# A change to a kernel

A Trainium2 kernel in Tile. Each change is traced through the code before it is run; then its result is given, and at the end why.

## The inputs

From the reference program:

~~~python
kernel_name = 'mk_adaln_d2_jaxref_r8_c41b63'
~~~

The reference program's inputs, by name, type and shape:

~~~text
L0_attn_x: float32 [8, 512, 128]
L0_attn_Wq: float32 [128, 128]
L0_attn_bq: float32 [128]
L0_attn_Aq: float32 [8, 128]
L0_attn_Bq: float32 [128, 8]
L0_attn_Wk: float32 [128, 128]
L0_attn_bk: float32 [128]
L0_attn_Ak: float32 [8, 128]
L0_attn_Bk: float32 [128, 8]
L0_attn_Wv: float32 [128, 128]
L0_attn_bv: float32 [128]
L0_attn_Av: float32 [8, 128]
L0_attn_Bv: float32 [128, 8]
L0_attn_Wo: float32 [128, 128]
L0_attn_bo: float32 [128]
L0_attn_Ao: float32 [8, 128]
L0_attn_Bo: float32 [128, 8]
L0_ffn_w_router: float32 [8, 128]
L0_ffn_W1: float32 [8, 512, 128]
L0_ffn_b1: float32 [8, 512]
L0_ffn_W2: float32 [8, 128, 512]
L0_ffn_b2: float32 [8, 128]
L0_ffn_Ws1: float32 [512, 128]
L0_ffn_bs1: float32 [512]
L0_ffn_Ws2: float32 [128, 512]
L0_ffn_bs2: float32 [128]
L0_c: float32 [8, 128]
L0_wmod: float32 [128, 768]
L1_attn_conv_w: float32 [128, 1, 4]
L1_attn_conv_b: float32 [128]
L1_attn_Win: float32 [128, 80]
L1_attn_b_in: float32 [80]
L1_attn_Wout: float32 [16, 128]
L1_attn_b_out: float32 [128]
L1_attn_A_log: float32 [16]
L1_ffn_dw_kernel: float32 [128, 1, 3]
L1_ffn_dw_bias: float32 [128]
L1_ffn_pw_w: float32 [128, 128]
L1_ffn_pw_b: float32 [128]
L1_ffn_router_w: float32 [8, 128]
L1_ffn_router_b: float32 [8]
L1_ffn_expert_w: float32 [8, 128, 128]
L1_ffn_expert_b: float32 [8, 128]
L1_ffn_out_w: float32 [128, 128]
L1_ffn_out_b: float32 [128]
L1_ffn_norm_w: float32 [128]
L1_ffn_ff_down_w: float32 [32, 128]
L1_ffn_ff_down_b: float32 [32]
L1_ffn_ff_up_w: float32 [128, 32]
L1_ffn_ff_up_b: float32 [128]
L1_c: float32 [8, 128]
L1_wmod: float32 [128, 768]
~~~

## The kernel

This version passes the check below. Parts that the changes do not touch are left out, as marked.

~~~python
import math
from contextlib import ExitStack
import concourse.bass as bass
import concourse.tile as tile
from concourse import mybir
from concourse.masks import make_identity
from concourse._compat import with_exitstack
from concourse.bass import IndirectOffsetOnAxis
FP = mybir.dt.float32
I32 = mybir.dt.int32
U32 = mybir.dt.uint32
AF = mybir.ActivationFunctionType
# ... lines 13 to 15 left out
B, S, D = 8, 512, 128
P = 128
NC4 = S // P
NT = B * NC4
NE, NF = 8, 4
# ... lines 21 to 25 left out
BLK = 256
PB = (6, 2)
PC = tuple(n * NC4 for n in PB)
CAP = tuple(n * S for n in PB)
NBLK = tuple(2 * n * S // BLK + NE - 1 for n in PB)
# ... lines 31 to 69 left out
):
    nc = tc.nc
    pin = tc.keep_in_program_order
    V, A, G, Q = (InOrder(e, pin) for e in (nc.vector, nc.scalar, nc.gpsimd, nc.sync))
# ... lines 74 to 80 left out
    xs = [ct([P, NC4, D], f"x{b}") for b in range(B)]
# ... lines 82 to 118 left out
    ones = ct([P, P], "ones")
    V.memset(ones, 1.0)
    before = ct([P, P], "before")
    V.tensor_tensor_scan(before, ones, ident, 0.0, ALU.mult, ALU.add)
    V.tensor_sub(before, before, ident)
    count = ct([P, NBLK[0]], "count")
    V.tensor_tensor_scan(count, ones[:, 0 : NBLK[0]], ones[:, 0 : NBLK[0]], 0.0, ALU.mult, ALU.add)
# ... lines 126 to 146 left out
    mod0 = ct([P, 6, B], "mod0")
    mod1 = ct([P, 6, B], "mod1")
    ga_rows = ct([P, B, D], "ga_rows")
    gab_rows = ct([P, B, D], "gab_rows")
    sb_rows = ct([P, B, D], "sb_rows")
    cb_rows = ct([P, B, D], "cb_rows")
# ... lines 153 to 159 left out
    def modulate(dst, pt, mod, ks, kc, b):
        A.activation(
# ... lines 162 to 164 left out
            bias=mod[:, ks, b : b + 1],
            scale=mod[:, kc, b : b + 1],
        )
    def folded(out, src):
# ... lines 169 to 172 left out
        while n > 1:
# ... lines 174 to 179 left out
            cut = (slice(None),) * (1 + len(lead))
            G.tensor_tensor(dst, src[cut + (slice(0, n),)], src[cut + (slice(n, 2 * n),)], ALU.add)
# ... lines 182 to 200 left out
    def root_begin(r, var, eps, scale=None, on=None):
        on = on or V
        v = stat.tile([P, NC4], FP, tag="var4", name="var4", bufs=8)
        if scale is None:
            on.tensor_scalar(v, var, eps, None, ALU.add)
        else:
            on.tensor_scalar(v, var, scale, eps, ALU.mult, ALU.add)
        G.tensor_tensor(r, v, mhalf, ALU.pow)
        return v
    def root_end(r, v, on=None):
        on = on or V
# ... lines 212 to 224 left out
    g_rows = [dram.tile([NE, S], FP, tag=f"g_rows{b}", name=f"g_rows{b}") for b in range(B)]
    m_rows = [dram.tile([B, D], FP, tag=f"m_rows{k}", name=f"m_rows{k}") for k in range(5)]
    h_chan = [dram.tile([P, S], FP, tag=f"h_chan{b}", name=f"h_chan{b}") for b in range(B)]
# ... lines 228 to 230 left out
    STEPS = 4 * 4 * B
# ... lines 232 to 235 left out
    with tc.tile_pool(name="at", bufs=2) as at, tc.tile_pool(name="sc", bufs=4, space=PSUM) as psc, tc.tile_pool(
        name="mx", bufs=2, space=PSUM
    ) as pmx:
# ... lines 239 to 250 left out
        def flat(ps):
            return ps.rearrange("p c t -> p (c t)")
# ... lines 253 to 255 left out
        A.dma_start(out=wq_sb, in_=wqkvo.rearrange("p n d -> p (n d)"))
        lora_sb = [early([8, S], f"lora{i}") for i in range(2)]
        for i in range(2):
            A.dma_start(out=lora_sb[i], in_=lora[:, 4 * i : 4 * i + 4, :].rearrange("r n d -> r (n d)"))
# ... lines 260 to 269 left out
        for b in range(3, B):
            load_x(b)
        load_later()
        def silu_c():
            A.activation(sc_t, col("c0", 0, 16), AF.Silu)
# ... lines 275 to 289 left out
        def clamp(mod, scale):
            for k in (2, 5):
                g = mod[:, k, :]
                mag = stat.tile([P, B], FP, tag="mag", name="mag")
# ... lines 294 to 297 left out
            if scale is not None:
                V.tensor_scalar(mod[:, 5, :], mod[:, 5, :], scale, None, ALU.mult)
        def low_rank():
            pl = bank("plr")
            for n in range(4):
                q = slice(n * D, (n + 1) * D)
# ... lines 304 to 308 left out
        gab = ct([P, B], "gab")
# ... lines 310 to 314 left out
        def mod_rows(src, dst, b0):
# ... lines 316 to 322 left out
            A.copy(dst[:, b0 : b0 + 4, :], pg)
# ... lines 324 to 328 left out
        def load_root(b, step=None):
# ... lines 330 to 332 left out
            if step != 0:
                root_end(r, batch.pop("root"), on=V if b == 0 else G)
        def keep_busy(n):
            ps = bank("idle")
            for _ in range(n):
                pin(T.matmul(ps[:, 0, :], lhsT=ident, rhs=ident, start=True, stop=True))
        def load_batch(b, step):
# ... lines 340 to 349 left out
            else:
                xh = batch[b].pop("xh")
# ... lines 352 to 357 left out
        def project_batch(b, step):
            d = batch[b]
            if step == 0:
                d["ps"] = ps = pair("pqk")
                for n in range(2):
                    pin(T.matmul(ps[:, n, :], lhsT=wqk[:, n, :], rhs=d["ht"], start=True, stop=True))
                d["q"] = ate.tile([P, S], FP, tag="qf", name="qf", bufs=2)
                A.activation(d["q"], ps[:, 0, :], AF.Identity, bias=bqs, scale=QSCALE)
            else:
                d["k"] = ate.tile([P, S], FP, tag="kf", name="kf", bufs=2)
                A.activation(d["k"], d.pop("ps")[:, 1, :], AF.Identity, bias=col("bk"))
        def values(b):
            ht = batch[b]["ht"]
            ps = bank("pv")
            for c in range(NC4):
                pin(
                    T.matmul(
                        ps[:, c, :], lhsT=ht[:, c * P : (c + 1) * P], rhs=wqk[:, 2, :], start=True, stop=True
                    )
                )
            A.copy(
                vaugs[b % 2].rearrange("p c h r -> p (c h) r")[:, :, 0:HD],
                flat(ps).rearrange("p (c d) -> p c d", d=HD),
# ... lines 381 to 414 left out
        def scores(t, half):
# ... lines 416 to 418 left out
            for i in range(2):
                j = 2 * half + i
                r = 32 * j
                ps = flat(bank("ps"))
                pin(
                    T.matmul(
                        ps, lhsT=kt[r : r + 32, kc * P : (kc + 1) * P], rhs=qt[r : r + 32, :], start=True, stop=True
                    )
                )
                out.append((j, ps))
            return out
        def exps(t, found):
            for j, ps in found:
                es = ate.tile([P, S], FP, tag="es", name="es", bufs=ES)
                A.activation(es, ps, AF.Exp)
                es_of[t, j] = es
        def weigh(g, qc):
            b, m = g // 4, g % 4
            q = slice(P * qc, P * qc + P)
            ps = bank("av")
            for kc in range(NC4):
                for j in range(4):
                    pin(
                        T.matmul(
                            ps[32 * j : 32 * j + 32, 0, :],
# ... lines 444 to 451 left out
            A.copy(part_of[g][:, qc, :], ps[:, 0, :])
        def normalise(g):
            b, m = g // 4, g % 4
            part = part_of.pop(g)
# ... lines 456 to 465 left out
        def channels_back(b):
# ... lines 467 to 471 left out
            A.copy(ot, flat(pt))
            wo = at.tile([P, D], FP, tag="wo", name="wo")
            G.tensor_tensor(wo, wqk[:, 3, :], ga_rows[:, b, :], ALU.mult)
            batch[b]["ot"], batch[b]["wo"] = ot, wo
        def out_proj(b):
            d = batch.pop(b)
            py = bank("py")
            for c in range(NC4):
                pin(T.matmul(py[:, c, :], lhsT=d["ot"][:, c * P : (c + 1) * P], rhs=d["wo"], start=True, stop=True))
            V.tensor_add(xs[b], xs[b], py)
# ... lines 482 to 485 left out
        after = {}
        def at_slot(s, do):
            after.setdefault(s, []).append(do)
        for g in range(4 * B):
# ... lines 490 to 504 left out
        for i, (src, dst) in enumerate(rows):
            for b0 in range(0, B, 4):
                at_slot(-8 + i + b0, lambda src=src, dst=dst, b0=b0: mod_rows(src, dst, b0))
        for b in range(B):
# ... lines 509 to 515 left out
            for i, s in enumerate((-30, -27 if b else -2, -24)):
# ... lines 517 to 525 left out
        for h in range(2):
            def kept(shape, name, kind=FP):
                return kp.tile(shape, kind, tag=f"{name}{h}", name=f"{name}{h}")
            half[h] = {
# ... lines 530 to 535 left out
                "next": kept([P, NE], "next"),
                "shift": kept([P, NE], "shift"),
                "of": kept([P, NBLK[h]], "of", I32),
                "row0": kept([P, NBLK[h]], "row0", I32),
                "bias": kept([P, NBLK[h], NF], "bias"),
                "tok": {},
            }
            V.tensor_scalar(half[h]["next"], count[:, 0:NE], float(CAP[h]), None, ALU.mult)
            G.memset(half[h]["gate"][:, :, NE : NE + 1], 1.0)
        chosen = {}
        def tokens(b, step):
# ... lines 547 to 553 left out
            elif step <= NC4:
# ... lines 555 to 557 left out
                A.activation(
# ... lines 559 to 561 left out
                    bias=chosen["nm"][:, c : c + 1],
                    scale=rs2[:, b * NC4 + c : b * NC4 + c + 1],
# ... lines 564 to 568 left out
        def turn(b):
# ... lines 570 to 574 left out
            A.copy(hf, flat(pt))
            Q.dma_start(out=h_chan[b], in_=hf)
            half[home(b)[0]]["hf"] = hf
        def route(b):
            h, j = home(b)
            hh, i4 = half[h], slice(NC4 * j, NC4 * j + NC4)
            pl = bank("pl")
            for c in range(NC4):
                pin(
                    T.matmul(
                        pl[:, c, 0:NE], lhsT=hh["hf"][:, c * P : (c + 1) * P], rhs=wrout_sb[:, 0, :], start=True, stop=True
                    )
                )
            A.copy(hh["probs"][:, i4, :], pl[:, :, 0:NE])
        def choose(b, step):
            h, j = home(b)
            hh, i4 = half[h], slice(NC4 * j, NC4 * j + NC4)
            pr = hh["probs"][:, i4, :]
# ... lines 593 to 596 left out
            elif step == 1:
                A.activation(pr, pr, AF.Exp)
# ... lines 599 to 605 left out
            else:
                rk = chosen.pop("rk")
                sel = chosen[b] = fr.tile([P, NC4, NE], FP, tag="sel", name="sel")
                V.tensor_scalar(sel, rk, 2.0, None, ALU.is_lt)
                which = hh["which"][:, :, i4, :]
                for k in range(2):
                    V.tensor_scalar(which[:, k, :, :], rk, float(k), None, ALU.is_equal)
                G.tensor_tensor(hh["gate"][:, i4, 0:NE], sel, pr, ALU.mult)
                tmp = fr.tile([P, 2, NC4, NE], FP, tag="tmp", name="tmp")
                G.tensor_tensor(tmp, which, pr.unsqueeze(1).to_broadcast([P, 2, NC4, NE]), ALU.mult)
                folded(hh["gates"][:, :, i4], tmp)
        def place(b, step):
            h, j = home(b)
            hh, i4 = half[h], slice(NC4 * j, NC4 * j + NC4)
            if step == 0:
                sel = chosen[b]
                ps = bank("pcount")
                counts = [ps[:, k, 0 : NC4 * NE] for k in range(2)]
                for m, dst in zip((before, ones), counts):
                    pin(T.matmul(dst, lhsT=m, rhs=sel.rearrange("p c e -> p (c e)"), start=True, stop=True))
                cnt = fr.tile([P, 2, NC4 * NE], FP, tag="cnt", name="cnt")
                A.copy(cnt, ps[:, 0:2, 0 : NC4 * NE])
                chosen["cnt"] = cnt
            elif step == 1:
                cnt = chosen.pop("cnt")
                ahead, tot = (cnt[:, k, :].rearrange("p (c e) -> p e c", e=NE) for k in range(2))
                nxt = hh["next"]
# ... lines 633 to 636 left out
            else:
                inc = chosen.pop("inc")
                tmp = fr.tile([P, 2, NC4, NE], FP, tag="tmp", name="tmp")
                at_e = inc.rearrange("p e c -> p c e").unsqueeze(1).to_broadcast([P, 2, NC4, NE])
                G.tensor_tensor(tmp, hh["which"][:, :, i4, :], at_e, ALU.mult)
                folded(hh["xrows"][:, :, i4], tmp)
                ux = chosen["ux", b] = fr.tile([P, 2, NC4], U32, tag="ux", name="ux")
                G.tensor_copy(ux, hh["xrows"][:, :, i4])
# ... lines 645 to 657 left out
        def table(h, step):
            hh, n, j = half[h], NBLK[h], CAP[h] // BLK
# ... lines 660 to 662 left out
            if step == 0:
                own = stat.tile([P, NE], FP, tag="own", name="own")
                V.scalar_tensor_tensor(own, count[:, 0:NE], -float(CAP[h]), hh["next"], ALU.mult, ALU.add)
# ... lines 666 to 682 left out
                V.scalar_tensor_tensor(hh["shift"], count[:, 0:NE], -float(CAP[h]), ahead, ALU.mult, ALU.add)
                blocks["ends"] = ends
            elif step == 1:
                cmb = blocks["cmb"] = tt(n * NE, "cmb").rearrange("p (n e) -> p n e", e=NE)
                V.tensor_tensor(
                    cmb,
                    count[:, 0:n].unsqueeze(2).to_broadcast(shape),
                    blocks.pop("ends").unsqueeze(1).to_broadcast(shape),
                    ALU.is_ge,
                )
                of = tt(n, "of")
                V.tensor_reduce(of, cmb, AX.X, ALU.add)
                V.tensor_scalar(of, of, float(NE - 1), None, ALU.min)
                V.tensor_copy(hh["of"], of)
                V.tensor_tensor(
                    cmb, of.unsqueeze(2).to_broadcast(shape), count[:, 0:NE].unsqueeze(1).to_broadcast(shape), ALU.is_equal
                )
            elif step == 2:
                wide = tt(n * NE, "wide").rearrange("p (n e) -> p n e", e=NE)
                V.tensor_tensor(wide, blocks["cmb"], hh["shift"].unsqueeze(1).to_broadcast(shape), ALU.mult)
                row0 = tt(n, "of")
# ... lines 704 to 706 left out
                V.tensor_copy(hh["row0"], row0)
            else:
# ... lines 709 to 712 left out
                folded(hh["bias"][:, :, f], wide)
        def rows_back(h):
            hh = half[h]
# ... lines 716 to 718 left out
            V.tensor_tensor(
                tmp, hh["which"], hh["shift"].unsqueeze(1).unsqueeze(1).to_broadcast(shape), ALU.mult
# ... lines 721 to 723 left out
            V.tensor_tensor(hh["yrows"], yr, hh["xrows"], ALU.add)
# ... lines 725 to 728 left out
        for k, (h, i) in enumerate(fills):
# ... lines 730 to 735 left out
        for b in range(B - 1):
# ... lines 737 to 753 left out
        def when(t, do, *args):
            events.setdefault(t, []).append(lambda: do(*args))
        def lt(shape, name, tag=None, bufs=1):
            return lw.tile(shape, FP, tag=tag or name, name=name, bufs=bufs)
        def b4(b):
            return slice(NC4 * b, NC4 * b + NC4)
        shared, turned = {}, {}
        def routed(h, i):
            def locate(it):
                it["e"], it["r"] = (
                    nc.values_load(
# ... lines 765 to 768 left out
                        skip_runtime_bounds_check_because="held to the last one by a minimum",
                    )
                    for name, most in (("of", NE - 1), ("row0", NE * CAP[h] - BLK))
# ... lines 772 to 786 left out
            def turn_in(it):
                ps = bank("pxt")
                for c in range(2):
                    pin(T.transpose(ps[:, c, :], it["xg"][:, c, :], ident))
                it["x"] = fw.tile([P, BLK], FP, tag="xt", name="xt", bufs=3)
                V.tensor_copy(it["x"], flat(ps)[:, 0:BLK])
            def leave(it, py):
                yb = fw.tile([P, 2, D], FP, tag="yb", name="yb", bufs=3)
                A.copy(yb, py[:, 0:2, :])
# ... lines 796 to 798 left out
            return {
# ... lines 800 to 804 left out
                "first": lambda py: None,
                "leave": leave,
                "bias": lambda f: half[h]["bias"][:, i, f : f + 1],
            }
        def everyone(b, i):
            h, j = home(b)
            hh = half[h]
# ... lines 812 to 817 left out
            def turn_in(it):
                pg = bank("pgt")
                c0 = NC4 * j + 2 * i
                for c in range(2):
                    pin(T.transpose(pg[0 : NE + 1, c, :], hh["gate"][:, c0 + c, :], ident))
                it["gt"] = fw.tile([NE + 1, BLK], FP, tag="gt", name="gt", bufs=4)
                V.tensor_copy(it["gt"], flat(pg)[0 : NE + 1, 0:BLK])
            def first(it, py):
                for c in range(2):
                    pin(
                        T.matmul(
                            py[:, c, :],
# ... lines 830 to 836 left out
            def leave(it, py):
                if i == 0:
                    shared[b] = lt([P, NC4, D], "sh", bufs=B)
                A.copy(shared[b][:, 2 * i : 2 * i + 2, :], py[:, 0:2, :])
            it = {
# ... lines 842 to 846 left out
                "bias": lambda f: col("bs1", f),
                "shared": True,
            }
            it["first"] = lambda py: first(it, py)
            return it
        def up(it):
# ... lines 853 to 856 left out
            for f in range(NF):
                A.activation(it["hid"][:, f, :], ph[:, f, :], AF.Gelu_apprx_tanh, bias=it["bias"](f))
        def down(it):
            py = bank("pyb")
            it["first"](py)
            for c in range(2):
                for f in range(NF):
                    pin(
                        T.matmul(
                            py[:, c, :],
# ... lines 867 to 873 left out
            it["leave"](it, py)
        gathered = {}
        def gather(b, n):
            c, k = n // 2, n % 2
            h, j = home(b)
            if n == 0:
                gathered[b] = lt([P, 2, NC4, D], "yg", bufs=3)
# ... lines 881 to 888 left out
        def combine(b, step):
# ... lines 890 to 902 left out
            else:
                gathered.pop(b)
# ... lines 905 to 911 left out
        k1 = {}
        def rows_out(src, n):
            pg = bank("prow")
            pin(T.matmul(pg[0:B, 0, :], lhsT=src, rhs=ident, start=True, stop=True))
            row = lt([P, S], "mrow", tag="gt1", bufs=2)[0:B, 0:D]
            A.copy(row, pg[0:B, 0, :])
            Q.dma_start(out=m_rows[n], in_=row)
        def rows_in(dst, n):
            for k, d in enumerate(dst):
                w = B // len(dst)
                Q.dma_start(out=d, in_=m_rows[n][w * k : w * k + w, :].partition_broadcast(P))
        def scaled_rows(k, c, n):
            g = stat.tile([P, B], FP, tag="mag", name="gcol")
            V.tensor_scalar(g, mod1[:, k, :], col(c), None, ALU.mult)
            rows_out(g, n)
        def states_1():
            rep = lt([16, 8, 16], "rep")
            V.tensor_copy(rep, ident[0:16, 0:16].unsqueeze(1).to_broadcast([16, 8, 16]))
            pr = flat(bank("prep"))
            pin(
                T.matmul(
                    pr[:, 0 : 6 + D], lhsT=rep.rearrange("n b m -> n (b m)"), rhs=ssm_sb, start=True, stop=True
                )
            )
            sr = k1["sr"] = lt([P, 6 + D], "sr")
            V.tensor_copy(sr, pr[:, 0 : 6 + D])
            hm = lt([P, 2], "hm")
            V.tensor_reduce(hm, ident.rearrange("p (s h n) -> p h s n", h=2, n=16), AX.XY, ALU.add)
            wop = k1["wop"] = lt([P, 2, D], "wop")
            for h in range(2):
                V.tensor_scalar(wop[:, h, :], sr[:, 6:], hm[:, h : h + 1], None, ALU.mult)
            bias = k1["bias"] = lt([P, 3], "sbias")
            V.tensor_copy(bias[:, 0:1], sr[:, 1:2])
            V.tensor_add(bias[:, 1:3], sr[:, 2:5:2], sr[:, 3:6:2])
            V.tensor_scalar(bias[:, 1:3], bias[:, 1:3], 0.5, None, ALU.mult)
            wip = k1["wip"] = lt([P, 3, 2, 32], "wip")
            V.memset(wip, 0.0)
            for h in range(2):
                c = slice(16 * h, 16 * h + 16)
                V.tensor_copy(wip[:, 0, h, c], win_sb[:, 0:16])
                for k in (1, 2):
                    two = win_sb[:, 32 * k - 16 : 32 * k + 16].rearrange("p (n two) -> p n two", two=2)
                    V.tensor_add(wip[:, k, h, c], two[:, :, 0], two[:, :, 1])
                    V.tensor_scalar(wip[:, k, h, c], wip[:, k, h, c], 0.5, None, ALU.mult)
        def states_2():
            sr = k1["sr"]
            an = k1["an"] = lt([P, 1], "an")
            A.activation(an, sr[:, 0:1], AF.Exp)
            V.tensor_scalar(an, an, -1.0, None, ALU.mult)
            small = k1["small"] = lt([P, 1], "small")
            V.tensor_scalar(small, an, -A_EPS, None, ALU.is_gt)
            large = lt([P, 1], "large")
            V.tensor_scalar(large, small, -1.0, 1.0, ALU.mult, ALU.add)
            asm = k1["asm"] = lt([P, 1], "asm")
            V.tensor_mul(asm, an, small)
            inva = k1["inva"] = lt([P, 1], "inva")
            V.scalar_tensor_tensor(inva, an, large, small, ALU.mult, ALU.add)
            V.reciprocal(inva, inva)
            V.tensor_mul(inva, inva, large)
        def pointwise():
            pwk = k1["pwk"] = lt([P, 3, D], "pwk")
            for t in range(3):
                V.tensor_scalar(pwk[:, t, :], l1w_sb[:, 0, :], col("dw_k", t), None, ALU.mult)
            pp = flat(bank("ppb"))
            pin(T.matmul(pp[:, 0:1], lhsT=l1w_sb[:, 0, :], rhs=col("dw_bias"), start=True, stop=True))
            pwb = k1["pwb"] = lt([P, 1], "pwb")
            V.tensor_add(pwb, pp[:, 0:1], col("pw_b"))
            pwb2 = k1["pwb2"] = lt([P, 1], "pwb2")
            V.tensor_scalar(pwb2, pwb, 0.5, None, ALU.mult)
        held = {}
        def centre(b, mv, rs, v):
            r = rs[:, b4(b)]
            root_end(r, v)
            nm = stat.tile([P, NC4], FP, tag="nm", name="nm")
            V.scalar_tensor_tensor(nm, mv[:, b4(b), 0], -1.0, r, ALU.mult, ALU.mult)
            xh = lt([P, NC4, D], "xh", bufs=2)
            for c in range(NC4):
                A.activation(
                    xh[:, c, :], xs[b][:, c, :], AF.Identity, bias=nm[:, c : c + 1], scale=r[:, c : c + 1]
                )
            return xh
        def channels(b, xh, ks, kc, lead, tail):
            hq = lt([P, S + 2], "hq", bufs=3)
            if lead:
                G.memset(hq[:, 0:lead], 0.0)
            if tail:
                G.memset(hq[:, lead + S : lead + S + tail], 0.0)
            pt = bank("ptn")
            for c in range(NC4):
# ... lines 1001 to 1011 stand in the diff
            held["xh", b] = centre(b, mv3, rs3, held.pop(("v3", b)))
        def ssm_bias(b):
            G.tensor_tensor(xs[b], xs[b], gab_rows[:, b : b + 1, :].to_broadcast([P, NC4, D]), ALU.add)
        def ssm_channels(b):
            held["hp", b] = channels(b, held.pop(("xh", b)), 0, 1, 1, 1)
        def ssm_conv(b, step):
            hp, n = held["hp", b], S - 1
            if step == 0:
                xc = held["xc", b] = lt([P, S], "xc", bufs=2)
                G.memset(xc[:, n:S], 0.0)
                V.tensor_scalar(xc[:, 0:n], hp[:, 0:n], col("conv_w", 0), col("conv_b"), ALU.mult, ALU.add)
            xc = held["xc", b]
            for k in (2 * step, 2 * step + 1):
                if k > 0:
                    V.scalar_tensor_tensor(
                        xc[:, 0:n], hp[:, k : k + n], col("conv_w", k), xc[:, 0:n], ALU.mult, ALU.add
# ... lines 1028 to 1040 stand in the diff
                            ps[32 * k : 32 * k + 32, :],
                            lhsT=k1["wip"][:, k, i, :],
                            rhs=xc,
                            start=(i == 0),
                            stop=(i == 1),
# ... lines 1046 to 1090 stand in the diff
                _, r, i = place_in_group(b)
                wo = held["wo", b] = lt([P, D], "wo1", bufs=4)
                G.tensor_tensor(wo[r, :], k1["wop"][r, i, :], ga_rows[r, b, :], ALU.mult)
        def ssm_out(b):
            _, r, _ = place_in_group(b)
            wo = held.pop(("wo", b))
            py = bank("py1")
# ... lines 1098 to 1104 stand in the diff
        x1s, ffn = {}, {}
        def ffn_root(b):
            held["v4", b] = root_begin(rs4[:, b4(b)], mv4[:, b4(b), 1], 1e-5)
        def ffn_centre(b):
            held["xh", b] = centre(b, mv4, rs4, held.pop(("v4", b)))
        def ffn_bias(b):
            G.tensor_tensor(xs[b], xs[b], cb_rows[:, b : b + 1, :].to_broadcast([P, NC4, D]), ALU.add)
        def ffn_channels(b):
            held["hq", b] = channels(b, held.pop(("xh", b)), 3, 4, 2, 0)
        def ffn_pointwise(b):
            hq = held.pop(("hq", b))
            pw = flat(bank("pw"))
            for t in range(3):
# ... lines 1118 to 1124 stand in the diff
                V.scalar_tensor_tensor(sl, th, 1.0, sl, ALU.add, ALU.mult)
            else:
                A.activation(sl, pw, AF.Silu, bias=k1["pwb"])
            G.tensor_tensor(x1, hq[:, 2 : S + 2], sl, ALU.add)
            x1s[b] = x1
        def ffn_logits(b):
            x1 = x1s[b]
            pl = bank("pl1")
            for c in range(NC4):
                pin(
                    T.matmul(
                        pl[:, c, 0:NE], lhsT=x1[:, c * P : (c + 1) * P], rhs=wrout_sb[:, 1, :], start=True, stop=True
                    )
                )
            lg = stat.tile([P, NC4, NE], FP, tag="prob", name="lg")
            V.tensor_tensor(lg, pl[:, :, 0:NE], rb_sb.unsqueeze(1).to_broadcast([P, NC4, NE]), ALU.add)
            ffn[b] = {"lg": lg}
        def ffn_ranks(b):
            lg = ffn[b]["lg"]
            shape = [P, NC4, NE, NE]
            pj, pe = lg.unsqueeze(2).to_broadcast(shape), lg.unsqueeze(3).to_broadcast(shape)
            gt = ffn[b]["gt"] = lw.tile(shape, FP, tag="rk_gt", name="rk_gt", bufs=2)
            eq = ffn[b]["eq"] = lw.tile(shape, FP, tag="rk_eq", name="rk_eq", bufs=2)
            V.tensor_tensor(eq, pj, pe, ALU.is_equal)
            G.tensor_tensor(eq, eq, tri.unsqueeze(1).to_broadcast(shape), ALU.mult)
            V.tensor_tensor(gt, pj, pe, ALU.is_gt)
        def ffn_chosen(b):
            f = ffn[b]
            lg, gt = f["lg"], f.pop("gt")
            V.tensor_tensor(gt, gt, f.pop("eq"), ALU.add)
            rk = f["rk"] = lt([P, NC4, NE], "rk", bufs=4)
            V.tensor_reduce(rk, gt, AX.X, ALU.add)
            z = f["z"] = lt([P, NC4, NE], "z", bufs=4)
            V.scalar_tensor_tensor(z, rk, 2.0, lg, ALU.is_lt, ALU.mult)
            sm = stat.tile([P, NC4], FP, tag="sm4", name="sm4")
            V.tensor_reduce(sm, z, AX.X, ALU.add)
            V.scalar_tensor_tensor(z, lg, 2.0, bc8(sm), ALU.mult, ALU.subtract)
        def ffn_tanh(b):
            A.activation(ffn[b]["z"], ffn[b]["z"], AF.Tanh, scale=0.5)
        def ffn_gates(b):
            f = ffn[b]
            z, rk = f.pop("z"), f.pop("rk")
            V.tensor_scalar(z, z, 1.0, 0.5, ALU.add, ALU.mult)
            gate = f["gate"] = stat.tile([P, NC4, NE], FP, tag="gate1", name="gate1")
            V.scalar_tensor_tensor(gate, rk, 2.0, z, ALU.is_lt, ALU.mult)
        def ffn_gates_out(b):
            pg = flat(bank("pgt1"))
            for c in range(NC4):
                pin(T.transpose(pg[0:NE, c * P : (c + 1) * P], ffn[b]["gate"][:, c, :], ident))
            gt = lt([NE, S], "gt1", bufs=2)
            A.copy(gt, pg[0:NE, :])
            Q.dma_start(out=g_rows[b], in_=gt)
        def ffn_spread(b, i):
            g = ffn[b].setdefault("g", [])
            gb = er.tile([P, 2, S], FP, tag="gb", name="gb", bufs=5)
            Q.dma_start(out=gb, in_=g_rows[b][2 * i : 2 * i + 2, :].partition_broadcast(P))
            g.append(gb)
        def sums_of(b):
            return 2 if b < 4 else 4 if b < B - 1 else 1
        def ffn_residual(b):
            f = ffn[b]
            xb = ek.tile([P, S], FP, tag="x1b", name="x1b", bufs=2)
            A.activation(xb, x1s[b], AF.Identity, bias=col("out_b"))
            f["xb"] = xb
        def add_up(b, x, w, start, stop):
            for c in range(NC4):
                pin(
                    T.matmul(
                        ffn[b]["r"][:, c, :],
                        lhsT=x[:, c * P : (c + 1) * P],
                        rhs=w,
                        start=(start and c == 0),
                        stop=stop,
                        skip_group_check=True,
                    )
                )
        def expert_in(b, e):
            pe = flat(bank("pe"))
            pin(T.matmul(pe, lhsT=l1w_sb[:, 2 + e, :], rhs=x1s[b], start=True, stop=True))
            ye = ek.tile([P, S], FP, tag="ye", name="ye", bufs=5)
            A.activation(ye, pe, AF.Silu, bias=col("eb", e))
            ffn[b]["ye", e] = ye
        def expert_gate(b, e):
            f = ffn[b]
            t = f["t", e] = er.tile([P, S], FP, tag="t", name="t", bufs=5)
            V.tensor_tensor(t, f.pop(("ye", e)), f["g"][e // 2][:, e % 2, :], ALU.mult)
            n = 1
            while 2 * n <= sums_of(b) and (e + 1) % (2 * n) == 0:
                G.tensor_tensor(t, f.pop(("t", e - n)), t, ALU.add)
                n *= 2
        def sum_begin(b):
            f = ffn[b]
            f["r"] = pair("r").rearrange("p a (c d) -> p (a c) d", d=D)[:, 0:NC4, :]
            add_up(b, f.pop("xb"), ident, True, False)
        def expert_sum(b, e):
            f = ffn[b]
            if ("t", e) in f:
                add_up(b, f.pop(("t", e)), l1w_sb[:, 1, :], False, e == NE - 1)
        def rms_squares(b):
# ... lines 1224 to 1226 left out
            for c in range(NC4):
                A.activation(sq, f["r"][:, c, :], AF.Square, accum_out=f["ss"][:, c : c + 1])
# ... lines 1229 to 1232 left out
        def rms_scale(b):
            f = ffn[b]
            root_end(f["rr"], f["v"])
            h2 = f["h2"] = ek.tile([P, NC4, D], FP, tag="h2", name="h2", bufs=1)
            for c in range(NC4):
                A.activation(h2[:, c, :], f["r"][:, c, :], AF.Copy, scale=f["rr"][:, c : c + 1])
            f["diag"] = ek.tile([P, D], FP, tag="diag", name="diag", bufs=4)
            G.tensor_scalar(f["diag"], ident, mod1[:, 5, b : b + 1], None, ALU.mult)
            f["up"] = ek.tile([32, D], FP, tag="futg", name="futg", bufs=4)
            G.tensor_tensor(f["up"], fut_sb, mpads[b // 4][0:32, b % 4, :], ALU.mult)
        def rms_turn(b):
            f = ffn[b]
            pt = bank("ph2")
            for c in range(NC4):
                pin(T.transpose(pt[:, c, :], f["h2"][:, c, :], ident))
            f["h2t"] = flat(lt([P, NC4, D], "h2t", tag="sh", bufs=B))
            A.activation(f["h2t"], flat(pt), AF.Copy, scale=col("norm_w"))
        def ff_down(b):
            f = ffn[b]
            pf = flat(bank("pf"))
            pin(T.matmul(pf[0:32, :], lhsT=fdt_sb, rhs=f["h2t"], start=True, stop=True))
            f["ff"] = ek.tile([32, S], FP, tag="ff", name="ff", bufs=4)
            A.activation(f["ff"], pf[0:32, :], AF.Gelu, bias=fdb_sb)
        def ff_up(b):
            f = ffn[b]
            pu = bank("pu")
            for c in range(NC4):
                q = slice(c * P, (c + 1) * P)
                pin(
                    T.matmul(
                        pu[:, c, :], lhsT=f["h2t"][:, q], rhs=f["diag"], start=(c == 0), stop=False, skip_group_check=True
                    )
                )
            for c in range(NC4):
                q = slice(c * P, (c + 1) * P)
                pin(
                    T.matmul(
                        pu[:, c, :], lhsT=f["ff"][:, q], rhs=f["up"], start=False, stop=True, skip_group_check=True
                    )
                )
            V.tensor_add(xs[b], xs[b], pu)
            Q.dma_start(out=out[b].rearrange("(c p) d -> p c d", p=P), in_=xs[b])
        work = [routed(0, i) for i in range(NBLK[0])]
        work += [everyone(b, i) for b in range(PB[0]) for i in range(BLK // P)]
        work += [routed(1, i) for i in range(NBLK[1])]
        work += [everyone(b, i) for b in range(PB[0], B) for i in range(BLK // P)]
        n = len(work)
        last = B - 1
        for (do, *args), t in zip(steps, (7, 9, 9, 10, 10, 11, 12, *range(13, 30))):
            when(t, do, last, *args)
        for i in range(TABLE):
            when(22 + i, table, 1, i)
        when(21, rows_back, 0)
        when(29, rows_back, 1)
        when(6, rows_out, mod1[:, 2, :], 0)
        when(7, scaled_rows, 2, "b_out", 1)
        when(9, rows_in, [ga_rows], 0)
        when(11, rows_in, [gab_rows], 1)
        when(12, rows_out, mod1[:, 5, :], 2)
        when(13, rows_out, mod0[:, 5, :], 3)
        when(14, scaled_rows, 5, "ff_up_b", 4)
        when(15, rows_in, mpads[0:2], 2)
        when(17, rows_in, [sb_rows], 3)
        when(19, rows_in, [cb_rows], 4)
        when(23, states_1)
        when(26, states_2)
        when(28, pointwise)
        def later(t, us):
            while us > 0:
                us -= 4.0 if t < n else 2.2
                t += 1
            return t
        def chain(h, t, lags):
            steps = ((chain_1, 0), (chain_1, 1), (chain_2, 0), (chain_2, 1), (chain_3, 0), (chain_3, 1), (chain_4,))
            for (do, *args), i in zip(steps, lags):
                when(t + i, do, h, *args)
        def lead_in(b, t):
            when(t, ssm_out, b)
            for i in range(2):
                when(later(t, 2 * i + 1) if t >= n else t, two_stats, b, mv4, i)
            for do, us in (
                (ffn_root, 4), (ffn_centre, 8), (ffn_channels, 12), (ffn_pointwise, 16), (ffn_logits, 22),
# ... lines 1315 to 1321 stand in the diff
                when(t + e, expert_in, b, e)
        for b in range(B):
            t = base[b]
# ... lines 1325 to 1332 stand in the diff
            when(t + every - 1 + lag, sum_begin, b)
            for e in range(every - 1, NE, every):
                when(t + e + lag, expert_sum, b, e)
            late = t + NE - 1 + lag
            when(late + 1, rms_squares, b)
            when(late + 2, rms_root, b)
            when(late + (4 if b < last else 3), rms_scale, b)
            when(late + (6 if b < last else 4), rms_turn, b)
        for bs, t in ((range(4), base[5] + NE), (range(4, 7), base[6] + 20), ((7,), base[7] + 16)):
            for b in bs:
                when(t, ff_down, b)
                when(t + 1 + (b - bs[0]), ff_up, b)
        t0 = NBLK[0] + 1
        for k in range(2 * PC[0]):
            when(t0 + (3 * k) // 10, gather, k // 8, k % 8)
        for b, ts in enumerate(
            (
                (36, 37, 38, 39, 40, 41, 47),
                (38, 39, 40, 41, 42, 43, 48),
                (41, 42, 43, 44, 45, 46, 49),
                (43, 44, 45, 46, 47, 48, 50),
                (46, 47, 48, 49, 50, 51, 52),
                (49, 50, 51, 52, 53, 54, 55),
            )
        ):
            for c in range(NC4):
                when(ts[0], combine, b, c)
            when(ts[1], combine, b, NC4)
            for i in range(2):
                when(ts[1], two_stats, b, mv3, i)
            when(ts[2], ssm_root, b)
            when(ts[3], ssm_centre, b)
            when(ts[4], ssm_channels, b)
# ... lines 1366 to 1385 stand in the diff
            for i in range(2):
                when(t + 5 + i, two_stats, b, mv3, i)
                when(t + 12 + i, ssm_conv, b, i)
            when(t + 7, ssm_root, b)
# ... lines 1390 to 1400 stand in the diff
        first += [(243 + i, i, what) for i in range(3) for what, d in ahead[1:] if i < d]
        first += [(252 + i, i, "fetch") for i in range(4)]
        for t, i, what in first:
            at_slot(t, lambda i=i, what=what: work[i][what](work[i]))
        for s in range(min(after), LAST):
            slot(s)
        ate_cm.__exit__(None, None, None)
        lw_cm = tc.tile_pool(name="lw", bufs=1, reuse_waits="tile")
        lw = lw_cm.__enter__()
        fw_cm = tc.tile_pool(name="fw", bufs=2, reuse_waits="tile")
        fw = fw_cm.__enter__()
        slots = iter(range(LAST, max(after) + 1))
        work[0]["turn_in"](work[0])
        work[1]["turn_in"](work[1])
        for i in range(n + 1):
            found = 0
            for s in slots:
                slot(s)
                found += s in after
                if found == 2:
                    break
            if i + 2 < n:
                work[i + 2]["turn_in"](work[i + 2])
            if i < n:
                up(work[i])
            if i >= 1:
                down(work[i - 1])
            for what, d in ahead:
                if i + d < n:
                    work[i + d][what](work[i + d])
            if i < n:
                for do in events.pop(i, []):
                    do()
        fw_cm.__exit__(None, None, None)
        route_cm.__exit__(None, None, None)
        ek_cm = tc.tile_pool(name="ek", bufs=1, reuse_waits="tile")
        ek = ek_cm.__enter__()
        er_cm = tc.tile_pool(name="er", bufs=1, side="right", reuse_waits="tile")
        er = er_cm.__enter__()
        for t in sorted(events):
            for do in events[t]:
                do()
        er_cm.__exit__(None, None, None)
        ek_cm.__exit__(None, None, None)
        lw_cm.__exit__(None, None, None)
def kernel(**inputs):
    import numpy as np
    import concourse.bacc as bacc
    from concourse.bass_utils import run_bass_kernel_spmd as run
    a = {k: np.asarray(v) for k, v in inputs.items()}
    def f(n):
        return a["L0_ffn_" + n]
    def q(n):
        return a["L0_attn_" + n]
    def s(n):
        return a["L1_attn_" + n]
    def g(n):
        return a["L1_ffn_" + n]
    columns = {
        "bq": q("bq"), "bk": q("bk"), "bv": q("bv"), "bo": q("bo"), "bs2": f("bs2"), "conv_b": s("conv_b"),
        "b_out": s("b_out"), "dw_bias": g("dw_bias"), "pw_b": g("pw_b"), "out_b": g("out_b"),
        "norm_w": g("norm_w"), "ff_up_b": g("ff_up_b"), "b1": f("b1").reshape(NE * NF, P).T,
        "bs1": f("bs1").reshape(NF, P).T, "eb": g("expert_b").T, "c0": a["L0_c"].T, "c1": a["L1_c"].T,
        "conv_w": s("conv_w").reshape(D, 4), "dw_k": g("dw_kernel").reshape(D, 3),
    }
    b_in = s("b_in")
    arrays = {
        "x": q("x"),
        "pcols": np.concatenate([columns[n].reshape(P, -1) for n in COLS], axis=1),
        "wqkvo": np.stack([q("W" + n).T for n in "qkvo"], axis=1),
        "lora": np.stack([q("A" + n) for n in "qkvo"] + [q("B" + n).T for n in "qkvo"], axis=1),
        "wmod": np.stack([a["L0_wmod"], a["L1_wmod"]], axis=1),
        "wrout": np.stack([f("w_router").T, g("router_w").T], axis=1),
        "w1t": np.concatenate([f("W1"), f("Ws1")[None]]).transpose(2, 0, 1),
        "w2t": np.concatenate([f("W2"), f("Ws2")[None]]).reshape(NE + 1, D, NF, P).transpose(3, 0, 2, 1),
        "b2": f("b2"),
        "win": s("Win"),
        "ssm": np.concatenate(
            [s("A_log")[:, None], b_in[:16, None], b_in[16:48].reshape(16, 2), b_in[48:].reshape(16, 2), s("Wout")],
            axis=1,
# ... lines 1481 to 1493 left out
    args.append(nc.dram_tensor("out_0", (B, S, D), FP, kind="ExternalOutput").ap())
# ... lines 1495 to 1498 left out
~~~

## The check

Each version is built for the chip and then run in the instruction-level simulator with its race detector on. The run must end, and the outputs must be finite and agree with the reference within bounds. A version can fail by a data race, a semaphore race, a deadlock, NaN or inf, wrong values, a read of memory that it has not written, or a refusal by the build. The simulator fills memory that was never written with NaN and refuses most reads of bytes that still belong to an earlier tile. Tile gives a tile its slot at its first write; tiles of one tag take their slots in the order in which the code first writes them, while other ready work may be reordered; a deadlock over slots is found when the kernel is built. The race detector takes semaphore waits and drains, with what follows from them, as order. Queue order serves between TensorE's matmuls and transposes, except in the row-tile case below; on another engine it does not order a compute instruction's write after an earlier compute instruction's read, whatever the distance. It also counts as data races, when nothing orders them, two engines on one PSUM bank and 32-partition quadrant, reads included; two matmuls from different row tiles of one tiling mode into one bank and quadrant; and two Pool instructions in which different Q7 cores both read or both write the same 16 partitions, the cores being counted from each operand's start partition. A wait on an engine's compute instruction covers its earlier compute instructions. Most reads of SBUF or PSUM bytes last written under another tensor's name are refused, padding included.

## Change 1, to the kernel above

~~~diff
--- before.py
+++ after.py
@@ -1001,11 +1001,11 @@
                 pin(T.transpose(pt[:, c, :], xh[:, c, :], ident))
             modulate(hq[:, lead : lead + S], pt, mod1, ks, kc, b)
             return hq
-        GROUPS = ((0, 1, 2, 3), (4, 5), (6, 7))
+        GROUPS = ((0, 1), (2, 3), (4, 5), (6, 7))
         def place_in_group(b):
-            h = next(h for h, g in enumerate(GROUPS) if b in g)
-            j = GROUPS[h].index(b)
-            return h, slice(32 * (j // 2), 32 * (j // 2) + 32), j % 2
+            return b // 2, rows_of(b // 2), b % 2
+        def rows_of(h):
+            return slice(32 * h, 32 * h + 32)
         def ssm_root(b):
             held["v3", b] = root_begin(rs3[:, b4(b)], mv3[:, b4(b), 1], 1e-5)
         def ssm_centre(b):
@@ -1028,13 +1028,13 @@
                     )
             if step == 1:
                 held.pop(("hp", b))
-        def ssm_project(h, s):
-            if s == 0:
-                for name in ("dl", "bi", "ci"):
-                    held[name] = lt([P, S], name)[0 : 16 * len(GROUPS[h]), :]
+        def ssm_project(h):
+            if h == 0:
+                for name in ("dl", "bi", "ci", "u", "da", "ts", "ab"):
+                    k1[name] = lt([P, S], name)
             ps = flat(bank("pj"))
-            for i in range(2):
-                xc = held.pop(("xc", GROUPS[h][2 * s + i]))
+            for i, b in enumerate(GROUPS[h]):
+                xc = held.pop(("xc", b))
                 for k in range(3):
                     pin(
                         T.matmul(
@@ -1046,45 +1046,39 @@
                         )
                     )
             for k, name in enumerate(("dl", "bi", "ci")):
-                A.copy(held[name][32 * s : 32 * s + 32, :], ps[32 * k : 32 * k + 32, :])
-        def chained(h, name, tag=None):
-            held[name] = lt([P, S], name, tag=tag)[0 : 16 * len(GROUPS[h]), :]
-            return held[name]
+                A.copy(of(h, name), ps[32 * k : 32 * k + 32, :])
+        def of(h, name):
+            return k1[name][rows_of(h), :]
         def of_states(h, name, i=0):
-            return k1[name][0 : 16 * len(GROUPS[h]), i : i + 1]
+            return k1[name][rows_of(h), i : i + 1]
         def chain_1(h, step):
-            dl = held["dl"]
+            dl, u = of(h, "dl"), of(h, "u")
             if step == 0:
                 V.tensor_scalar(dl, dl, of_states(h, "bias"), None, ALU.add)
-                u = chained(h, "u")
                 V.scalar_tensor_tensor(u, dl, -1.0, dl, ALU.mult, ALU.min)
             else:
-                u = held["u"]
                 A.activation(u, u, AF.Exp)
-                A.activation(u, u, AF.Ln, bias=ones[0 : 16 * len(GROUPS[h]), 0:1])
+                A.activation(u, u, AF.Ln, bias=ones[rows_of(h), 0:1])
         def chain_2(h, step):
-            dl, u = held["dl"], held["u"]
+            dl, u, da, ts = (of(h, name) for name in ("dl", "u", "da", "ts"))
             if step == 0:
                 V.scalar_tensor_tensor(dl, dl, 0.0, u, ALU.max, ALU.add)
-                da = chained(h, "da")
                 G.tensor_scalar(da, dl, of_states(h, "asm"), None, ALU.mult)
-                ts = chained(h, "ts")
                 G.tensor_scalar(ts, da, 1.0 / 6.0, 0.5, ALU.mult, ALU.add)
                 G.tensor_tensor(ts, ts, da, ALU.mult)
                 G.tensor_scalar(ts, ts, 1.0, of_states(h, "small"), ALU.add, ALU.mult)
             else:
-                A.activation(chained(h, "ab"), dl, AF.Exp, scale=of_states(h, "an"))
+                A.activation(of(h, "ab"), dl, AF.Exp, scale=of_states(h, "an"))
         def chain_3(h, step):
+            bs = of(h, "da")
             if step == 0:
-                bs = chained(h, "bs", "da")
-                V.tensor_scalar(bs, held["ab"], -1.0, of_states(h, "inva"), ALU.add, ALU.mult)
+                V.tensor_scalar(bs, of(h, "ab"), -1.0, of_states(h, "inva"), ALU.add, ALU.mult)
             else:
-                bs = held["bs"]
-                V.tensor_add(bs, bs, held["ts"])
-                V.scalar_tensor_tensor(bs, held["bi"], of_states(h, "bias", 1), bs, ALU.add, ALU.mult)
+                V.tensor_add(bs, bs, of(h, "ts"))
+                V.scalar_tensor_tensor(bs, of(h, "bi"), of_states(h, "bias", 1), bs, ALU.add, ALU.mult)
         def chain_4(h):
-            hh, ci = held["u"], held["ci"]
-            V.tensor_tensor_scan(hh, held["ab"], held["bs"], 0.0, ALU.mult, ALU.add)
+            ci, hh = of(h, "ci"), of(h, "u")
+            V.tensor_tensor_scan(hh, of(h, "ab"), of(h, "da"), 0.0, ALU.mult, ALU.add)
             V.scalar_tensor_tensor(ci, ci, of_states(h, "bias", 2), hh, ALU.add, ALU.mult)
         def out_weights(h):
             for b in GROUPS[h]:
@@ -1098,7 +1092,7 @@
             for c in range(NC4):
                 pin(
                     T.matmul(
-                        py[:, c, :], lhsT=held["ci"][r, c * P : (c + 1) * P], rhs=wo[r, :], start=True, stop=True
+                        py[:, c, :], lhsT=k1["ci"][r, c * P : (c + 1) * P], rhs=wo[r, :], start=True, stop=True
                     )
                 )
             V.tensor_add(xs[b], xs[b], py)
@@ -1118,7 +1112,7 @@
                 pin(T.matmul(pw, lhsT=k1["pwk"][:, t, :], rhs=hq[:, t : t + S], start=(t == 0), stop=(t == 2)))
             x1 = flat(lt([P, NC4, D], "x1", tag="sh", bufs=B))
             sl = lt([P, S], "sl", tag="xc", bufs=2)
-            if b in GROUPS[0]:
+            if b < 4:
                 th = lt([P, S], "th", tag="gt1", bufs=2)
                 A.activation(th, pw, AF.Tanh, bias=k1["pwb2"], scale=0.5)
                 V.tensor_scalar(sl, pw, k1["pwb"], 0.5, ALU.add, ALU.mult)
@@ -1315,7 +1309,7 @@
                 (ffn_ranks, 24), (ffn_chosen, 28), (ffn_tanh, 30), (ffn_gates, 32), (ffn_gates_out, 36),
             ):
                 when(later(t, us), do, b)
-        base = [n + 5 + NE * b + (5 if b > 5 else 0) for b in range(B)]
+        base = [n + NE * b + (5 if b > 5 else 0) for b in range(B)]
         for b in range(B):
             t = base[b]
             for e in range(NE):
@@ -1325,8 +1319,8 @@
             for e in range(NE):
                 when(t + e + 3, expert_gate, b, e)
             for i in range(NE // 2):
-                when(max(t - 3 + 2 * i, n + 5), ffn_spread, b, i)
-            when(t - 1, ffn_residual, b)
+                when(max(t - 3 + 2 * i, n), ffn_spread, b, i)
+            when(max(t - 1, n), ffn_residual, b)
             when(t + 5, ffn_bias, b)
             every = sums_of(b)
             lag = 4 if every == 1 else 5 if every == 2 else 6
@@ -1352,7 +1346,7 @@
                 (41, 42, 43, 44, 45, 46, 49),
                 (43, 44, 45, 46, 47, 48, 50),
                 (46, 47, 48, 49, 50, 51, 52),
-                (49, 50, 51, 52, 53, 54, 55),
+                (47, 48, 49, 50, 51, 52, 55),
             )
         ):
             for c in range(NC4):
@@ -1366,20 +1360,20 @@
             for i in range(2):
                 when(ts[5], ssm_conv, b, i)
             when(ts[6], ssm_bias, b)
-        when(44, ssm_project, 0, 0)
-        when(49, ssm_project, 0, 1)
-        when(53, out_weights, 0)
-        chain(0, 50, (0, 0, 1, 2, 3, 3, 4))
-        for b in GROUPS[0]:
-            lead_in(b, 55 + b)
-        when(59, ssm_project, 1, 0)
+        for h, t, lags in ((0, 44, (0, 1, 1, 2, 3, 4, 4)), (1, 49, (0, 0, 1, 2, 3, 3, 4))):
+            when(t, ssm_project, h)
+            when(t + 2, out_weights, h)
+            chain(h, t + 1, lags)
+            for b in GROUPS[h]:
+                lead_in(b, t + 6 + b % 2)
+        when(53, ssm_project, 2)
         for k in range(2 * PC[1]):
             when(n - 2 + k // 3, gather, PB[0] + k // 8, k % 8)
-        when(n + 8, out_weights, 1)
-        chain(1, n + 5, (0, 1, 2, 4, 6, 7, 8))
-        lead_in(4, n + 14)
-        lead_in(5, n + 18)
-        for b, t in ((6, n + 10), (7, n + 13)):
+        when(n + 3, out_weights, 2)
+        chain(2, n + 1, (0, 1, 2, 4, 6, 7, 8))
+        lead_in(4, n + 10)
+        lead_in(5, n + 14)
+        for b, t in ((6, n + 5), (7, n + 8)):
             for c in range(NC4):
                 when(t + c, combine, b, c)
             when(t + 4, combine, b, NC4)
@@ -1390,11 +1384,11 @@
             when(t + 9, ssm_centre, b)
             when(t + 10, ssm_bias, b)
             when(t + 11, ssm_channels, b)
-        when(n + 20, out_weights, 2)
-        when(n + 27, ssm_project, 2, 0)
-        chain(2, n + 28, (0, 1, 2, 4, 6, 7, 8))
-        lead_in(6, n + 37)
-        lead_in(7, n + 44)
+        when(n + 15, out_weights, 3)
+        when(n + 22, ssm_project, 3)
+        chain(3, n + 23, (0, 1, 2, 4, 6, 7, 8))
+        lead_in(6, n + 32)
+        lead_in(7, n + 39)
         LAST = 2 * STEPS + 8
         ahead = ("fetch", 4), ("fetch_1", 3), ("fetch_2", 2)
         first = [(243 + i, i, "locate") for i in range(4)]
~~~

### Trace

1. The diff, in order.
- GROUPS becomes four pairs. `place_in_group` gives `(b//2, rows 32h..32h+32, b%2)`, and `rows_of` is new.
- `ssm_project(h)` loses its `s` argument. At h=0 it makes seven [P,S] tiles dl, bi, ci, u, da, ts, ab in `k1`, and copies into rows 32h.
- `chained` goes. `of` is new, and chain_1..4 work on row slices; bs becomes "da" itself.
- `ssm_out` reads `k1["ci"]`.
- The tanh branch tests `b < 4`.
- `base` moves 5 earlier, with clamps at n for `ffn_spread` and `ffn_residual`.
- Batch 5's times become (47..52, 55).
- The schedule of project, out_weights, chain, lead_in and the combines of 6 and 7 moves.

2. Constants: NBLK = (12·512/256+7, 4·512/256+7) = (31, 15), so n = 31+12+15+4 = 62. Events below 62 run inside the work loop, the rest after `ek` and `er` open.

3. Could something use `ek` or `er` before 62? base[0]=62. `ffn_spread` of batch 0 falls at 62, 62, 63, 65, `ffn_residual` at max(61,62)=62, and `expert_in` at 62..69. The clamps keep all of them at or after the opening.

4. Names. `held["dl"]`, `held["u"]`, `held["bs"]` and `held["ci"]` have no remaining reader. `table` has a local `of`, which shadows the new function only there. `k1` receives bias, an, small, asm and inva at 23 and 26, and wop at 23. Each is [P,...] and written over all 128 partitions.

5. Are the constants right at rows 64..127? `rep` copies the 16 states 8 times, so `sr` holds them on partitions 0..127. `hm` comes from `"p (s h n)"` with h=2, n=16, s=4, so partition p has half (p//16)%2. Rows 32h..32h+15 belong to i=0 and the next 16 to i=1. `wip[:, k, i]` fills columns 16i..16i+15 of 32, so `ps` row 16i+m is batch i, matching `wop[r, i, :]`. Values are preserved.

6. First writes before reads. For each h, `A.copy(of(h, name), ps[32*k...])` fills all 32 rows and 512 columns of dl, bi, ci. chain_1 writes u; chain_2 writes da, ts, ab. chain_3 overwrites da after ts has consumed it, and chain_4 reads ab and da, writing u. No step reads another group's rows, and `ci` of group h is not overwritten by group h+1.

7. Order in time.
- Group 0: conv 41 and 43, project 44, chain 45, 46, 46, 47, 48, 49, 49, `ssm_out` 50 and 51.
- Group 1: conv 46 and 48, project 49, chain 50, 50, 51, 52, 53, 53, 54, out 55 and 56. Equal slots keep registration order.
- Group 2: conv 51 and 52, project 53, chain 63..71, out 72 and 76.
- Group 3: conv step 0 at 79 and 82, project 84, chain 85..93, out 94 and 101.
- `wo` is written at 46, 51, 65, 77, each before its `ssm_out`; four slots suffice.

8. Batch 5 combines at 47. Its last gather is k=47: 32 + 141//10 = 46, and its shared rows come from item 42, `down` at i=43. Batch 6 combines from 67, its gathers being at 60..62; batch 7 from 70, gathers 62..65. The third-previous `yg` is combined before each new one: batch 5's starts at 44, batch 2 having ended at 42.

9. Tag "xc" has two slots, shared with `sl`. First writes run: xc0 41, xc1 43, freed 44; xc2 46, xc3 48, freed 49; xc4 51, xc5 52, freed 53; sl0 54, sl1 55, sl2 59, sl3 60; xc6 79, sl4 80, xc7 82. Then sl5: `lead_in(5, n + 14)` with 16 µs at 2.2 gives 8 slots, so slot 84. `lead_in(5)` is registered before `when(n + 22, ssm_project, 3)`, so sl5 wants a slot while xc6 and xc7 hold both. Is this a cycle?

10. Following it: sl5's first write is `A.activation(sl, pw, AF.Silu...)`. The xc tiles are released by project 3's TensorE matmuls, which need only xc6, xc7 and a PSUM bank. xc7's last write is at 83 on VectorE, ahead of sl5. TensorE's own sequence between the pw matmuls and the pj matmuls contains nothing that reads sl5; the next event registered at 84 is project itself. ScalarE waits, TensorE advances, the slots free, then sl5 runs. Earlier banks drain through instructions ahead of sl5. `bank`'s body is left out, but only pw and pj stand open around this point. No cycle over the printed lines; it does cost a stall.

11. Other tags. xh (2): 76 takes batches 4 and 6, both freed at 78; 79 takes 7 and 80 takes 5. hq (3): hq4 and hp6 at 78, hp7 81, hq5 82, at most three. "sh" (8): shared 0..5 are combined by 48; x1_0 and x1_1 come at 54 and 55. At 104 the live ones are h2t0..3, x1_5 and x1_6. gb, ye, t and r keep their offsets from `base`.

12. `lead_in` ends before its consumers. `ffn_gates_out` falls at 59, 60, 66, 68, 89, 93, 111, 118; the first `ffn_spread` is at 62, 67, 75, 83, 91, 99, 112, 120. `ffn_pointwise` precedes `expert_in` each time (80 against 94 for batch 4, 109 against 123 for batch 7).

13. xs updates. `ssm_bias` at 47, 48, 49, 50, 52, 55 follows each centre and precedes `ssm_out` and its statistics. `ffn_bias` for batch 0 is at 67, after centre at 52; for batch 7 at 128, after 105.

14. Operand rules. `ssm_out` takes K=32 at 0, 32, 64 or 96 for both `lhsT` and `rhs`; the Trainium skill's TensorE page allows those row starts. One batch's four matmuls stay in one row tile, and its bank is read by `V.tensor_add` before the slot turns over. VectorE inputs and pointer scalars all use `rows_of(h)`, so one quadrant each and no two-quadrant hang.

15. Pool cores. G operations on rows 32h count cores from partition 32h, so core 0 serves 32..47 there while a full-height G operation uses core 2. Does anything order these pairs? The kernel above already has such operations: `wo[r, :]` at rows 32..63 for batches 2 and 3 beside full-height adds and memsets, with no explicit wait in the source, and it passes the same detector. That is evidence that the pairs are ordered by what the builder emits, but `InOrder`'s body is left out. The new chain_2 operations at 32, 64, 96 are of this kind; no printed line makes them unordered.

16. Space: the seven [P,S] tags were there before with the same shapes, one buffer each, so no growth.

17. Weighing: no certain fault found. The riskiest new accesses are the Pool operations of chain_2 at rows 32h (possible race) and sl5 at slot 84, closed by project's matmuls depending on nothing behind sl5. Values, names and lifetimes hold, so the version is expected to pass.

Verdict before the run: it passes the check (chance of passing: 82 in 100).

### Result

The version passed the check.

## Why change 1 passed

A near version deadlocked:

~~~text
DeadlockException: Deadlock detected!
Tile sl_10753 (needed by I-10756, InstTensorScalarPtr from kernel.py::48) is waiting for a slot of tag 'xc' of pool 'lw' (bufs=2); all of that tag's slots are held by xc_10534, xc_10742.
If the tiles on a line above must be live at the same time, raise bufs= for their tag or give some of them another tag.
  line 1489, in kernel: with tile.TileContext(nc) as tc:
~~~

From that version to this one:

~~~diff
--- before.py
+++ after.py
@@ -1347,5 +1347,5 @@
                 (43, 44, 45, 46, 47, 48, 50),
                 (46, 47, 48, 49, 50, 51, 52),
-                (49, 50, 51, 52, 53, 54, 55),
+                (47, 48, 49, 50, 51, 52, 55),
             )
         ):
@@ -1367,5 +1367,5 @@
             for b in GROUPS[h]:
                 lead_in(b, t + 6 + b % 2)
-        when(55, ssm_project, 2)
+        when(53, ssm_project, 2)
         for k in range(2 * PC[1]):
             when(n - 2 + k // 3, gather, PB[0] + k // 8, k % 8)
~~~

The tightest place is tag "xc" of pool `lw`, two slots, shared by the convolution's `xc` and `sl = lt([P, S], "sl", tag="xc", bufs=2)`. A pair of `xc` tiles is held until `ssm_project` has read both.

In the passing version batch 4 first writes `xc` at event 51 and batch 5 at 52. `when(53, ssm_project, 2)` reads both, and `lead_in(0, 50)` brings `ffn_pointwise` at 54. The code therefore issues the reads that free the slots before `sl` asks for one.

The near version had batch 5 at `(49, 50, 51, 52, 53, 54, 55)` and the projection at 55. Both `xc` tiles were live at 54 when `sl` came, and their readers stood later in the code. The message fits: `sl_10753` waits on an `InstTensorScalarPtr` while two `xc` tiles hold the tag. Likely that is batch 0's `V.tensor_scalar(sl, pw, k1["pwb"], 0.5, ALU.add, ALU.mult)`, with batches 4 and 5 holding. VectorE is wrapped by `InOrder`, so later VectorE work stands behind that write. Which later instruction closes the cycle is not named.

The rule is the checker's: first writes of one tag go in code order, and a slot cycle is found at build.

On a chip. No chip run of this version is shown, and a pass in the simulator leaves that open.

The trace in hindsight. The forecast was right. Step 9 decided it: "xc4 51, xc5 52, freed 53; sl0 54" is the spacing that the near version lacked, though the trace passed over it and ranked sl5 and the Pool operations as riskier. Step 10 has a false count: "only pw and pj stand open around this point". Batch 1's `f["r"]` is begun at 70+1+5 = 76 and still read by `rms_scale` at 82+4 = 86; batch 2's begins at 84. For these two the step's "Earlier banks drain through instructions ahead of sl5" is false as well. The pass shows that sl5 at 84, asked for while xc6 and xc7 are held, closes no cycle, and that the detector finds no Pool race. Steps 10 and 15 rested partly on the left-out bodies of `bank` and `InOrder`.

To carry over. When a schedule edit moves tiles that share a tag, list their first writes and last readers in code order, and check that a new first write finds a slot whose last reader is issued earlier. If it does not, follow what the blocked engine holds up.
